# A change to a kernel

A Trainium2 kernel in raw Bass. Each change is traced through the code before it is run; then its result is given, and at the end why.

## The inputs

From the reference program:

~~~python
kernel_name = 'mk_seq_preln_d1_jaxref_r8_4159b4'
~~~

The reference program's inputs, by name, type and shape:

~~~text
L0_attn_x: float32 [8, 256, 256]
L0_attn_log_decay: float32 [16]
L0_attn_Wq: float32 [256, 256]
L0_attn_Wk: float32 [256, 256]
L0_attn_Wv: float32 [256, 256]
L0_attn_Wo: float32 [256, 256]
L0_attn_Wg1: float32 [256, 16]
L0_attn_Wg2: float32 [16, 256]
L0_attn_norm_w: float32 [256]
L0_ffn_router_w: float32 [256, 8]
L0_ffn_gate_w: float32 [8, 256, 512]
L0_ffn_up_w: float32 [8, 256, 512]
L0_ffn_down_w: float32 [8, 512, 256]
~~~

## The kernel

This version passes the check below. Parts that the changes do not touch are left out, as marked.

~~~python
from contextlib import ExitStack
import concourse.bass as bass
from concourse import mybir
ALU = mybir.AluOpType
ACT = mybir.ActivationFunctionType
AX = mybir.AxisListType
F32 = mybir.dt.float32
BF16 = mybir.dt.bfloat16
I32 = mybir.dt.int32
U32 = mybir.dt.uint32
P = 128
EPS = 1e-5
class Tile:
    def __init__(self, pair, half):
        self.pair, self.half = pair, half
    def index(self):
        return self.pair * 2 + self.half
    def later(self, n):
        return Tile(self.pair + (self.half + n) // 2, (self.half + n) % 2)
    def known(self):
        return isinstance(self.pair, int)
def lightning_block(nc, x, log_decay, wq, wk, wv, wo, wg1, wg2, norm_w, router_w, gate_w, up_w, down_w, out):
    B, N, D = x.shape
    H = log_decay.shape[0]
    HD = D // H
    E, _, F = gate_w.shape
    T = B * N // P
    KC = D // P
    FC = F // P
    HPC = P // HD
    SLOTS = T + E - 1
    ROOM = B * N + P
    ROWS = E * ROOM + P
    GU = 2 * KC * F
    EW = GU + FC * D
    REST = D + 2
    ROW = D + REST
    SKIP = 1 << 20
    assert N == 2 * P and D == 2 * P and F == 512 and H * HD == D and HD == 16
    x_rows = x.rearrange("b n d -> (b n) d")
    out_rows = out.rearrange("b n d -> (b n) d")
    sorted_rows = nc.dram_tensor("sorted_rows", (ROWS, ROW), F32, kind="Internal").ap()
    with ExitStack() as ctx:
        def sb(name, shape, dt=F32):
            return ctx.enter_context(nc.sbuf_tensor(name, shape, dt))
        def ps(name):
            return ctx.enter_context(nc.psum_tensor(name, [P, 512], F32))
        sems = {}
        def sem(name):
            if name not in sems:
                sems[name] = ctx.enter_context(nc.semaphore(name))
            return sems[name]
        w_exp = sb("w_exp", [P, E * EW])
        w_qkvg = sb("w_qkvg", [P, KC, 4 * D])
        w_o = sb("w_o", [P, KC, D])
        w_g1T = sb("w_g1T", [HD, D])
        w_g2 = sb("w_g2", [HD, D])
        w_r = sb("w_r", [P, KC, E])
        nw = sb("nw", [P, KC])
# ... lines 60 to 62 left out
        same_head = sb("same_head", [P, P])
        neg_half = sb("neg_half", [P, H])
        parity = sb("parity", [P, 2])
        ld_row = sb("ld_row", [P, H])
        ld_exp = sb("ld_exp", [P, D])
        ld_col = sb("ld_col", [P, KC])
        dist = sb("dist", [P, P])
        ahead = sb("ahead", [P, P])
        behind = sb("behind", [P, 1])
        decay = sb("decay", [P, H, P])
        k_decay = sb("k_decay", [P, D])
        q_decay = sb("q_decay", [P, KC, P])
        desc = sb("desc", [P, E])
        base = sb("base", [P, E])
        pad_row = sb("pad_row", [P, ROW])
        xin = [sb(f"xin{i}", [P, D]) for i in range(2)]
        xn = [sb(f"xn{i}", [P, D]) for i in range(2)]
# ... lines 80 to 84 left out
        qk = [sb(f"qk{i}", [P, 2 * D]) for i in range(2)]
        vx = [sb(f"vx{i}", [P, H // 2, 2, 2 * HD]) for i in range(2)]
        tg = [sb(f"tg{i}", [P, D]) for i in range(2)]
        qkT = [sb(f"qkT{i}", [P, 2 * KC, P]) for i in range(2)]
        q_blocks = [sb(f"q_blocks{i}", [P, KC, HPC, P]) for i in range(2)]
        kd = sb("kd", [P, D])
        qd = sb("qd", [P, KC, P])
# ... lines 92 to 148 left out
        tok_u = [sb(f"tok_u{i}", [P, 1], U32) for i in range(2)]
        xsT = [sb(f"xsT{i}", [P, KC, P]) for i in range(2)]
        hT = [probs[:, FC * i:FC * (i + 1), :] for i in range(2)]
        sg = [probs[:, FC * (i + 2):FC * (i + 3), :].rearrange("p c t -> p (c t)") for i in range(2)]
        hh = [q_blocks[i][:, 0, 0:FC, :].rearrange("p c t -> p (c t)") for i in range(2)]
        yo = [sb(f"yo{i}", [P, D]) for i in range(2)]
        PJ0, PJ1, TR, XT, SC0, SC1, OT, M = [ps(n) for n in ("PJ0", "PJ1", "TR", "XT", "SC0", "SC1", "OT", "M")]
        SC = [SC0, SC1]
        def v_heads(buf, c):
            pairs = HPC // 2
            flat = buf[:, c * pairs:(c + 1) * pairs, :, :].rearrange("p j a b -> p j (a b)")
            both = flat.rearrange("p j (a b) -> p j b a", a=4)[:, :, :, 0:4:3]
            return both.rearrange("p j b a -> p j a b")
        block = ctx.enter_context(nc.Block())
        def ready(eng, name, tile, per=1, extra=0):
            eng.wait_ge(sem(name), tile.index() * per + per + extra)
        def settle(eng):
            eng.sem_inc(sem("waited"), 1)
        def landed(eng, name, tile, n=1):
            eng.wait_ge(sem(f"{name}{tile.half}"), tile.pair * 16 * n + 16 * n)
        def freed(eng, name, tile, back=2, per=1, at=None):
            n = (tile.index() - back) * per + (per if at is None else at)
            if isinstance(n, int) and n <= 0:
                return
            eng.wait_ge(sem(name), n)
        def run_steps(eng, step, lo, hi):
            n = lo
            while n < hi:
                if n == 4:
                    with eng.Fori(2, (T - 2) // 2) as pair:
                        for half in range(2):
                            step(Tile(pair, half), None)
                    n = T - 2
                else:
                    step(Tile(n // 2, n % 2), n)
                    n += 1
        def valid(tile, n, shift):
            return n is None or 0 <= n + shift < T
        def pipeline(eng, parts):
            def step(tile, n):
                for part, shift in parts:
                    if valid(tile, n, shift):
                        part(tile.later(shift))
            run_steps(eng, step, -2, T + 2)
        def expert_pipeline(eng, parts):
            def step(s, n):
                for part, shift in parts:
                    if n is None or 0 <= n + shift < SLOTS:
                        part(s.later(shift))
            for n in range(-1, 4):
                step(Tile(n // 2, n % 2), n)
            with eng.Fori(2, (SLOTS - 1) // 2) as pair:
                step(Tile(pair, 0), None)
                step(Tile(pair, 1), None)
            for n in (SLOTS - 1, SLOTS):
                step(Tile(n // 2, n % 2), n)
        @block.sync
        def _(sp):
            for i, w in enumerate((wq, wk)):
                sp.dma_start(w_qkvg[:, :, i * D:(i + 1) * D], w.rearrange("(c p) e -> p c e", p=P)).then_inc(sem("w_qk_in"), 16)
            def load_x(t):
                freed(sp, "ln1", t)
                sp.dma_start(xin[t.half][:, :], x_rows[bass.ds(t.index() * P, P), :]).then_inc(sem(f"x_in{t.half}"), 16)
            def load_residual(t):
                if not (t.known() and t.index() < 2):
                    sp.wait_ge(sem(f"sorted{t.half}"), t.pair * 16)
                sp.dma_start(pay[t.half][:, D:2 * D], x_rows[bass.ds(t.index() * P, P), :]).then_inc(sem(f"res_in{t.half}"), 16)
            def load_expert(t):
                e = bass.ds(t.pair, 1)
                if t.half == 0:
                    for i, w in enumerate((gate_w, up_w)):
                        sp.dma_start(w_exp[:, bass.ds(t.pair * EW + i * KC * F, KC * F)].rearrange("p (c f) -> p c f", c=KC),
                                     w[e, :, :].rearrange("a (c p) f -> p (a c) f", p=P)).then_inc(sem("w_exp"), 16)
                else:
                    sp.dma_start(w_exp[:, bass.ds(t.pair * EW + GU, FC * D)].rearrange("p (c d) -> p c d", c=FC),
                                 down_w[e, :, :].rearrange("a (c p) d -> p (a c) d", p=P)).then_inc(sem("w_exp"), 16)
            pipeline(sp, [(load_x, 2), (load_residual, -1), (load_expert, 0)])
            sp.wait_ge(sem("pad"), 2)
            sp.wait_ge(sem("fill_row"), 1)
            for e in range(E):
                r = nc.sync.value_load(fill_row[0:1, e:e + 1], min_val=0, max_val=E * ROOM - P)
                sp.dma_start(sorted_rows[bass.ds(r, P), :], pad_row[:, :]).then_inc(sem("filled"), 16)
            sp.wait_ge(sem("filled"), 16 * E)
            sp.wait_ge(sem("spare_filled"), 16)
            sp.wait_ge(sem("sorted0"), 16 * (T // 2))
            sp.wait_ge(sem("sorted1"), 16 * (T // 2))
            sp.wait_ge(sem("slot_row"), 1)
            def row_of(s):
                return nc.sync.value_load(slot_row[0:1, bass.ds(s.index(), 1)], min_val=0, max_val=E * ROOM)
            def load_xs(s):
                r = row_of(s)
                freed(sp, "xsT_ps", s)
                sp.dma_start(xs[s.half][:, :], sorted_rows[bass.ds(r, P), 0:D]).then_inc(sem(f"xs_in{s.half}"), 16)
            def load_rest(s):
                r = row_of(s)
                freed(sp, "yo", s)
                sp.dma_start(rest[s.half][:, :], sorted_rows[bass.ds(r, P), D:ROW]).then_inc(sem(f"rest_in{s.half}"), 16)
            expert_pipeline(sp, [(load_xs, 1), (load_rest, -1)])
        @block.gpsimd
        def _(pool):
            pool.dma_start(ld_row[:, :], log_decay.rearrange("(a h) -> a h", a=1).broadcast_to([P, H])).then_inc(sem("ld_in"), 16)
            nc.gpsimd.memset(ident[:], 0.0).then_inc(sem("zeroed"), 1)
            pool.wait_ge(sem("zeroed"), 1)
            nc.gpsimd.affine_select(out=ident[:], in_=ident[:], compare_op=ALU.not_equal, fill=1.0, base=0,
                                    pattern=[[-1, P]], channel_multiplier=1).then_inc(sem("ident"), 1)
            for i in range(2):
                nc.gpsimd.memset(q_blocks[i][:], 0.0).then_inc(sem("q_zeroed"), 1)
                nc.gpsimd.memset(vx[i][:], 0.0).then_inc(sem("v_zeroed"), 1)
            nc.gpsimd.iota(dist[:], pattern=[[1, P]], base=0, channel_multiplier=-1,
                           allow_small_or_imprecise_dtypes=True).then_inc(sem("dist"), 1)
            nc.gpsimd.iota(ahead[:], pattern=[[1, P]], base=1, channel_multiplier=0,
                           allow_small_or_imprecise_dtypes=True).then_inc(sem("dist"), 1)
            nc.gpsimd.iota(behind[:], pattern=[[0, 1]], base=P - 1, channel_multiplier=-1,
                           allow_small_or_imprecise_dtypes=True).then_inc(sem("dist"), 1)
            pool.wait_ge(sem("dist"), 1)
            nc.gpsimd.tensor_scalar(dist[:], dist[:], 0.0, None, ALU.max).then_inc(sem("dist"), 1)
            nc.gpsimd.memset(same_head[:], 1.0).then_inc(sem("sh"), 1)
            blocks = same_head[:].rearrange("p (h d) -> p h d", d=HD)
            pool.wait_ge(sem("sh"), 1)
            nc.gpsimd.affine_select(out=blocks, in_=blocks, compare_op=ALU.is_ge, fill=0.0, base=0,
                                    pattern=[[-HD, HPC], [0, HD]], channel_multiplier=1).then_inc(sem("sh"), 1)
            pool.wait_ge(sem("sh"), 2)
            nc.gpsimd.affine_select(out=blocks, in_=blocks, compare_op=ALU.is_ge, fill=0.0, base=HD - 1,
                                    pattern=[[HD, HPC], [0, HD]], channel_multiplier=-1).then_inc(sem("sh"), 1)
            nc.gpsimd.memset(neg_half[:], -0.5).then_inc(sem("neg_half"), 1)
            nc.gpsimd.memset(ones_bf[:], 1.0).then_inc(sem("ones"), 1)
            pool.wait_ge(sem("ones"), 1)
            nc.gpsimd.affine_select(out=upper[:], in_=ones_bf[:], compare_op=ALU.is_gt, fill=0.0, base=0,
                                    pattern=[[1, P]], channel_multiplier=-1).then_inc(sem("ones"), 1)
            nc.gpsimd.memset(seen[:], 0.0).then_inc(sem("ones"), 1)
            nc.gpsimd.iota(desc[:], pattern=[[-1, E]], base=E, channel_multiplier=0,
                           allow_small_or_imprecise_dtypes=True).then_inc(sem("ones"), 1)
            nc.gpsimd.iota(base[:], pattern=[[ROOM, E]], base=0, channel_multiplier=0,
                           allow_small_or_imprecise_dtypes=True).then_inc(sem("ones"), 1)
            nc.gpsimd.iota(tok[:], pattern=[[0, 1]], base=0, channel_multiplier=1).then_inc(sem("tok"), 1)
            nc.gpsimd.iota(steps[:], pattern=[[0, E], [P, T]], base=0, channel_multiplier=0,
                           allow_small_or_imprecise_dtypes=True).then_inc(sem("consts"), 1)
            nc.gpsimd.memset(zero_row[:], 0.0).then_inc(sem("consts"), 1)
            nc.gpsimd.iota(slot_no[:], pattern=[[1, SLOTS], [0, E]], base=0, channel_multiplier=0,
                           allow_small_or_imprecise_dtypes=True).then_inc(sem("consts"), 1)
            nc.gpsimd.iota(woff_e[:], pattern=[[EW, E]], base=0, channel_multiplier=0,
                           allow_small_or_imprecise_dtypes=True).then_inc(sem("consts"), 1)
            nc.gpsimd.memset(pad_row[:, 0:ROW - 1], 0.0).then_inc(sem("pad"), 1)
            nc.gpsimd.memset(pad_row[:, ROW - 1:ROW].bitcast(I32), SKIP).then_inc(sem("pad"), 1)
            pool.wait_ge(sem("decay_exp"), H)
            nc.gpsimd.affine_select(out=decay[:], in_=decay[:], compare_op=ALU.is_ge, fill=0.0, base=0,
                                    pattern=[[0, H], [1, P]], channel_multiplier=-1).then_inc(sem("decay"), 1)
            pool.wait_ge(sem("pad"), 2)
            pool.dma_start(sorted_rows[E * ROOM:ROWS, :], pad_row[:, :]).then_inc(sem("spare_filled"), 16)
            def decays(t):
                if t.half == 0:
                    ready(pool, "qk_silu", t)
                    pool.wait_ge(sem("k_decay"), 1)
                    if not (t.known() and t.index() == 0):
                        pool.wait_ge(sem("state_ps"), t.pair)
                    nc.gpsimd.tensor_tensor(kd[:], qk[0][:, D:2 * D], k_decay[:], ALU.mult).then_inc(sem("kd"), 1)
                else:
                    ready(pool, "qkT", t)
                    pool.wait_ge(sem("q_decay"), KC)
                    if not (t.known() and t.index() == 1):
                        freed(pool, "pv", t, per=4)
                    nc.gpsimd.tensor_tensor(qd[:], qkT[1][:, 0:KC, :], q_decay[:], ALU.mult).then_inc(sem("qd"), 1)
            def inverse_root(t, dst, mid, src, scale, eps, name):
                nc.gpsimd.tensor_scalar(mid, src, scale, eps, ALU.mult, ALU.add).then_inc(sem(name + "_sum"), 1)
                ready(pool, name + "_sum", t)
                settle(pool)
                nc.gpsimd.tensor_tensor(dst, mid, neg_half[:, 0:dst.shape[1]], ALU.pow).then_inc(sem(name), 1)
            def ln1_root(t):
                ready(pool, "ln1_mv", t)
                freed(pool, "ln1", t)
                settle(pool)
                inverse_root(t, rs1[t.half][:], ve1[t.half][:], mv1[t.half][:, 1:2], 1.0, EPS, "ln1_rs")
            def ln2_root(t):
                ready(pool, "ln2_mv", t)
                freed(pool, "x2n", t)
                settle(pool)
                inverse_root(t, rs2[t.half][:], ve2[t.half][:], mv2[t.half][:, 1:2], 1.0, EPS, "ln2_rs")
            def sort(t):
                if t.known() and t.index() < 2:
                    pool.wait_ge(sem("tok"), 1)
                else:
                    pool.wait_ge(sem(f"sorted{t.half}"), t.pair * 16)
                    ready(pool, "tok", t)
                settle(pool)
                nc.gpsimd.tensor_copy(pay[t.half][:, ROW - 1:ROW].bitcast(I32), tok[:]).then_inc(sem("tok_in"), 1)
                ready(pool, "tok_in", t)
                settle(pool)
                nc.gpsimd.tensor_scalar(tok[:], tok[:], float(P), None, ALU.add).then_inc(sem("tok"), 1)
                ready(pool, "pos", t)
                settle(pool)
                pool.indirect_dma_start(out=sorted_rows, out_offset=bass.IndirectOffsetOnAxis(ap=pos[t.half][:, 0:1], axis=0),
                                        in_=pay[t.half][:, :], in_offset=None).then_inc(sem(f"sorted{t.half}"), 16)
            pool.wait_ge(sem("neg_half"), 1)
            pipeline(pool, [(ln1_root, 2), (decays, 1), (sort, -2), (ln2_root, -1)])
            def store(s):
                ready(pool, "yo", s)
                settle(pool)
                pool.indirect_dma_start(out=out_rows, out_offset=bass.IndirectOffsetOnAxis(ap=tok_u[s.half][:, 0:1], axis=0),
                                        in_=yo[s.half][:, :], in_offset=None, bounds_check=B * N - 1,
                                        oob_is_err=False).then_inc(sem(f"stored{s.half}"), 16)
            with pool.Fori(0, SLOTS // 2) as pair:
                store(Tile(pair, 0))
                store(Tile(pair, 1))
            store(Tile(SLOTS // 2, 0))
            pool.wait_ge(sem("stored0"), 16 * (SLOTS // 2 + 1))
            pool.wait_ge(sem("stored1"), 16 * (SLOTS // 2))
        @block.scalar
        def _(act):
            with nc.allow_non_contiguous_dma("4,096 numbers, once"):
                act.dma_start(w_g1T[:, :], wg1.rearrange("d k -> k d")).then_inc(sem("w_g12_in"), 16)
            act.dma_start(w_g2[:, :], wg2).then_inc(sem("w_g12_in"), 16)
            act.dma_start(w_qkvg[:, :, 2 * D:3 * D], wv.rearrange("(c p) e -> p c e", p=P)).then_inc(sem("w_v_in"), 16)
            act.dma_start(w_o[:, :, :], wo.rearrange("(c p) e -> p c e", p=P)).then_inc(sem("w_o_in"), 16)
            with nc.allow_non_contiguous_dma("256 numbers, once"):
                act.dma_start(nw[:, :], norm_w.rearrange("(c p) -> p c", p=P)).then_inc(sem("w_o_in"), 16)
            act.dma_start(w_r[:, :, :], router_w.rearrange("(c p) e -> p c e", p=P)).then_inc(sem("w_r_in"), 16)
            act.wait_ge(sem("ld_in"), 16)
            act.wait_ge(sem("dist"), 4)
            for h in range(H):
                nc.scalar.activation(decay[:, h, :], dist[:], ACT.Exp, scale=ld_row[:, h:h + 1]).then_inc(sem("decay_exp"), 1)
            nc.scalar.activation(ld_exp[:].rearrange("p (h d) -> p h d", d=HD),
                                 ld_row[:].rearrange("p (h a) -> p h a", a=1).broadcast_to([P, H, HD]), ACT.Copy).then_inc(sem("ld_exp"), 1)
            act.wait_ge(sem("ld_exp"), 1)
            nc.scalar.activation(k_decay[:], ld_exp[:], ACT.Exp, scale=behind[:, 0:1]).then_inc(sem("k_decay"), 1)
            act.wait_ge(sem("w_g_ps"), 1)
            nc.scalar.activation(w_qkvg[:, :, 3 * D:4 * D], M[:, :].rearrange("p (c e) -> p c e", c=KC), ACT.Copy).then_inc(sem("w_g"), 1)
            act.wait_ge(sem("ld_T"), KC)
            for c in range(KC):
                nc.scalar.activation(ld_col[:, c:c + 1], TR[:, c * P:c * P + 1], ACT.Copy).then_inc(sem("ld_col"), 1)
            act.wait_ge(sem("ld_col"), KC)
            for c in range(KC):
                nc.scalar.activation(q_decay[:, c, :], ahead[:], ACT.Exp, scale=ld_col[:, c:c + 1]).then_inc(sem("q_decay"), 1)
            def xT_out(t):
                ready(act, "xT_ps", t)
                freed(act, "vg_ps", t)
                nc.scalar.activation(xT[t.half][:].rearrange("p c t -> p (c t)"), XT[:, 0:D], ACT.Copy).then_inc(sem("xT"), 1)
            def oT_out(t):
                ready(act, "pv", t, 4)
                freed(act, "o_turned", t)
                nc.scalar.activation(oT[t.half][:].rearrange("p c t -> p (c t)"), OT[:, 0:D], ACT.Copy).then_inc(sem("oT"), 1)
            def onT_out(t):
                ready(act, "on_turned", t)
                freed(act, "attn_ps", t)
                nc.scalar.activation(onT[t.half][:].rearrange("p c t -> p (c t)"), XT[:, 0:D], ACT.Copy).then_inc(sem("onT"), 1)
            def qk_silu(t):
                ready(act, "qk_ps", t)
                freed(act, "qkT_ps", t)
                if t.half == 0:
                    if not (t.known() and t.index() == 0):
                        act.wait_ge(sem("kd"), t.pair)
                nc.scalar.activation(qk[t.half][:, :], PJ0[:, :], ACT.Silu).then_inc(sem("qk_silu"), 1)
            def v_silu(t):
                ready(act, "vg_ps", t)
                freed(act, "pv", t, per=4)
                if t.known() and t.index() < 2:
                    act.wait_ge(sem("v_zeroed"), 2)
                for c in range(KC):
                    nc.scalar.activation(v_heads(vx[t.half], c),
                                         PJ1[:, c * P:(c + 1) * P].rearrange("p (j a b) -> p j a b", a=2, b=HD),
                                         ACT.Silu).then_inc(sem("v"), 1)
                freed(act, "og", t)
                nc.scalar.activation(tg[t.half][:], PJ1[:, D:2 * D], ACT.Tanh,
                                     scale=0.5).then_inc(sem("tg"), 1)
            def qkT_out(t):
                ready(act, "qkT_ps", t)
                freed(act, "scored", t, per=4)
                if t.half == 1 and not (t.known() and t.index() == 1):
                    act.wait_ge(sem("qd"), t.pair)
                if t.known() and t.index() == 0:
                    act.wait_ge(sem("parity"), 2)
                if t.known() and t.index() < 2:
                    act.wait_ge(sem("q_zeroed"), 2)
                for j in range(HPC // 2):
                    r = slice(32 * j, 32 * j + 32)
                    for a in range(2):
                        nc.scalar.activation(q_blocks[t.half][r, :, 2 * j + a, :], TR[r, 0:D].rearrange("p (c t) -> p c t", c=KC),
                                             ACT.Copy, scale=parity[r, a:a + 1])
                lo = KC if t.half == 0 else 0
                nc.scalar.activation(qkT[t.half][:, lo:, :].rearrange("p c t -> p (c t)"), TR[:, lo * P:], ACT.Copy).then_inc(sem("qkT"), 1)
            def square(t):
                ready(act, "og", t)
                freed(act, "hsum", t)
                nc.scalar.activation(sq[t.half][:], og[t.half][:], ACT.Square).then_inc(sem("sq"), 1)
            def x2T_out(t):
                ready(act, "x2T_ps", t)
                freed(act, "logits_ps", t)
                nc.scalar.activation(x2T[t.half][:].rearrange("p c t -> p (c t)"), XT[:, D:2 * D], ACT.Copy).then_inc(sem("x2T"), 1)
            def logits_tanh(t):
                ready(act, "logits_ps", t)
                freed(act, "route", t)
                nc.scalar.activation(th[t.half][:], M[:, 0:E], ACT.Tanh, scale=0.5).then_inc(sem("th"), 1)
            pipeline(act, [(oT_out, -1), (xT_out, 1), (square, -1), (qk_silu, 1), (x2T_out, -2), (v_silu, 1),
                           (logits_tanh, -2), (qkT_out, 1), (onT_out, -1)])
            def xsT_out(s):
                ready(act, "xsT_ps", s)
                freed(act, "up_ps", s)
                nc.scalar.activation(xsT[s.half][:].rearrange("p c t -> p (c t)"), XT[:, 0:D], ACT.Copy).then_inc(sem("xsT"), 1)
            def h_silu(s):
                ready(act, "gate2_ps", s)
                freed(act, "hh", s)
                nc.scalar.activation(sg[s.half][:], SC0[:, :], ACT.Silu).then_inc(sem("sg"), 1)
            def hT_out(s):
                ready(act, "hT_ps", s)
                freed(act, "down_ps", s)
                nc.scalar.activation(hT[s.half][:].rearrange("p c t -> p (c t)"), TR[:, :], ACT.Copy).then_inc(sem("hT"), 1)
            expert_pipeline(act, [(hT_out, -1), (h_silu, 0), (xsT_out, 1)])
        @block.vector
        def _(dve):
            dve.wait_ge(sem("w_o_in"), 32)
            for c in range(KC):
                nc.vector.tensor_scalar(w_o[:, c, :], w_o[:, c, :], nw[:, c:c + 1], 3.0 / 8.0, ALU.mult, ALU.mult).then_inc(sem("w_o"), 1)
            def layer_norm(t, src, st, mv, name):
                nc.vector.bn_stats(st[t.half][:], src).then_inc(sem(name + "_st"), 1)
                ready(dve, name + "_st", t)
                settle(dve)
                nc.vector.bn_aggr(mv[t.half][:], st[t.half][:]).then_inc(sem(name + "_mv"), 1)
            def scale_rows(t, src, dst, mv, rs, name, done):
                ready(dve, name + "_rs", t)
                nc.vector.tensor_scalar(dst, src, mv[t.half][:, 0:1], rs[t.half][:, 0:1],
                                        ALU.subtract, ALU.mult).then_inc(sem(done), 1)
            def ln1(t):
                landed(dve, "x_in", t)
                freed(dve, "ln1_rs", t)
                layer_norm(t, xin[t.half][:], st1, mv1, "ln1")
            def ln1_rows(t):
                freed(dve, "xT_ps", t)
                scale_rows(t, xin[t.half][:], xn[t.half][:], mv1, rs1, "ln1", "ln1")
            def gate(t):
                ready(dve, "o_turned", t)
                ready(dve, "tg", t)
                freed(dve, "on", t)
                nc.vector.scalar_tensor_tensor(out=og[t.half][:], in0=tg[t.half][:], scalar=1.0,
                                               in1=M[:, 0:D], op0=ALU.add, op1=ALU.mult).then_inc(sem("og"), 1)
            def apply_decay(g):
                def part(t):
                    dve.wait_ge(sem("scored"), t.index() * 4 + g + 1)
                    freed(dve, "pv", t, back=1, per=4, at=g + 1)
                    if t.known() and t.index() == 0:
                        dve.wait_ge(sem("decay"), 1)
                    nc.vector.tensor_tensor(probs[:, 4 * g:4 * g + 4, :].rearrange("p h c -> p (h c)"), SC[g % 2][:, :],
                                            decay[:, 4 * g:4 * g + 4, :].rearrange("p h c -> p (h c)"), ALU.mult).then_inc(sem("probs"), 1)
                return part
            def state_out(t):
                if t.half == 0:
                    dve.wait_ge(sem("state_ps"), t.pair + 1)
                    if not (t.known() and t.index() == 0):
                        dve.wait_ge(sem("pv"), t.pair * 8)
                    nc.vector.tensor_tensor(state[:], OT[:, D:2 * D].rearrange("p (c e) -> p c e", c=KC),
                                            same_head[:].rearrange("p (a e) -> p a e", a=1).broadcast_to([P, KC, P]),
                                            ALU.mult).then_inc(sem("state"), 1)
            def head_sums(t):
                p = t.half
                ready(dve, "sq", t)
                freed(dve, "hroot", t)
                nc.vector.tensor_reduce(hsum[p][:], sq[p][:].rearrange("p (h d) -> p h d", d=HD), AX.X,
                                        ALU.add).then_inc(sem("hsum"), 1)
                ready(dve, "hsum", t)
                nc.vector.tensor_scalar(hmean[p][:], hsum[p][:], 1.0 / HD, 4 * EPS, ALU.mult, ALU.add).then_inc(sem("hmean"), 1)
                ready(dve, "hmean", t)
                nc.vector.tensor_scalar(hbits[p][:], hmean[p][:].bitcast(U32), 1, None, ALU.logical_shift_right).then_inc(sem("hbits"), 1)
                ready(dve, "hbits", t)
                nc.vector.tensor_scalar(hguess[p][:], hbits[p][:], -1.0, float(0x5F3759DF), ALU.mult, ALU.add).then_inc(sem("hguess"), 1)
            def square_root1(t):
                p = t.half
                ready(dve, "hguess", t)
                y = hguess[p][:].bitcast(F32)
                nc.vector.tensor_tensor(hsq[p][:], y, y, ALU.mult).then_inc(sem("hsq1"), 1)
            def times_mean1(t):
                p = t.half
                ready(dve, "hsq1", t)
                nc.vector.scalar_tensor_tensor(out=hstep[p][:], in0=hsq[p][:], scalar=-0.5, in1=hmean[p][:],
                                               op0=ALU.mult, op1=ALU.mult).then_inc(sem("hstep1"), 1)
            def root1(t):
                p = t.half
                ready(dve, "hstep1", t)
                nc.vector.scalar_tensor_tensor(out=hfirst[p][:], in0=hstep[p][:], scalar=1.5, in1=hguess[p][:].bitcast(F32),
                                               op0=ALU.add, op1=ALU.mult).then_inc(sem("hfirst"), 1)
            def square_root2(t):
                p = t.half
                ready(dve, "hfirst", t)
                nc.vector.tensor_tensor(hsq[p][:], hfirst[p][:], hfirst[p][:], ALU.mult).then_inc(sem("hsq2"), 1)
            def times_mean2(t):
                p = t.half
                ready(dve, "hsq2", t)
                nc.vector.tensor_tensor(hstep[p][:], hsq[p][:], hmean[p][:], ALU.mult).then_inc(sem("hstep2"), 1)
            def polynomial(t):
                p = t.half
                ready(dve, "hstep2", t)
                nc.vector.scalar_tensor_tensor(out=hpoly[p][:], in0=hstep[p][:], scalar=-10.0 / 3.0, in1=hstep[p][:],
                                               op0=ALU.add, op1=ALU.mult).then_inc(sem("hpoly"), 1)
            def root2(t):
                p = t.half
                ready(dve, "hpoly", t)
                freed(dve, "on", t)
                nc.vector.scalar_tensor_tensor(out=hroot[p][:], in0=hpoly[p][:], scalar=5.0, in1=hfirst[p][:],
                                               op0=ALU.add, op1=ALU.mult).then_inc(sem("hroot"), 1)
            def normalise(t):
                ready(dve, "hroot", t)
                freed(dve, "on_turned", t)
                nc.vector.tensor_tensor(on[t.half][:].rearrange("p (h d) -> p h d", d=HD),
                                        og[t.half][:].rearrange("p (h d) -> p h d", d=HD),
                                        hroot[t.half][:].rearrange("p (h a) -> p h a", a=1).broadcast_to([P, H, HD]),
                                        ALU.mult).then_inc(sem("on"), 1)
            def residual_ln2(t):
                ready(dve, "attn_ps", t)
                landed(dve, "res_in", t)
                res = pay[t.half][:, D:2 * D]
                nc.vector.tensor_tensor(res, res, M[:, D:2 * D], ALU.add).then_inc(sem("x1"), 1)
                ready(dve, "x1", t)
                freed(dve, "ln2_rs", t)
                layer_norm(t, res, st2, mv2, "ln2")
            def ln2_rows(t):
                scale_rows(t, pay[t.half][:, D:2 * D], pay[t.half][:, 0:D], mv2, rs2, "ln2", "x2n")
# ... lines 562 to 576 left out
            def place(t):
                p = t.half
                ready(dve, "rank_ps", t)
                nc.vector.tensor_tensor(rank[p][:], M[:, 16:16 + E], base[:], ALU.add).then_inc(sem("rank"), 1)
                nc.vector.tensor_tensor(seen[:], seen[:], mask[p][:], ALU.add).then_inc(sem("seen"), 1)
                ready(dve, "rank", t)
# ... lines 583 to 585 left out
                ready(dve, "posf", t)
                if not (t.known() and t.index() < 2):
                    dve.wait_ge(sem(f"sorted{p}"), t.pair * 16)
                nc.vector.tensor_copy(pos[p][:], posf[p][:]).then_inc(sem("pos"), 1)
            dve.wait_ge(sem("ones"), 5)
            dve.wait_ge(sem("sh"), 3)
            for a in range(2):
                nc.vector.tensor_reduce(parity[:, a:a + 1], same_head[:, HD * a:P:2 * HD], AX.X, ALU.add).then_inc(sem("parity"), 1)
            first_roots = [(square_root1, -1), (times_mean1, -1), (root1, -1)]
            roots = [(square_root2, -1), (times_mean2, -1), (polynomial, -1), (root2, -1)]
            pipeline(dve, [(ln1, 2), (ln2_rows, -2), (gate, -1), (ln1_rows, 2), (apply_decay(0), 0), (head_sums, -1),
                           *first_roots, (apply_decay(1), 0), (state_out, 0), *roots, (apply_decay(2), 0), (choose, -2), (normalise, -1),
                           (apply_decay(3), 0), (place, -2), (residual_ln2, -1)])
            links = [0]
            def link(ins):
                links[0] += 1
                ins.then_inc(sem("table_step"), 1)
                dve.wait_ge(sem("table_step"), links[0])
            dve.wait_ge(sem("counts_ps"), 1)
            dve.wait_ge(sem("consts"), 4)
            link(nc.vector.tensor_copy(cnt[:], M[0:1, 32:32 + E]))
            link(nc.vector.tensor_tensor(fill_f[:], cnt[:], base[0:1, :], ALU.add))
            nc.vector.tensor_copy(fill_row[:], fill_f[:]).then_inc(sem("fill_row"), 1)
            link(nc.vector.tensor_tensor(over[:], cnt[:].rearrange("p (e a) -> p e a", a=1).broadcast_to([1, E, T]), steps[:], ALU.is_gt))
            link(nc.vector.tensor_reduce(need[:], over[:], AX.X, ALU.add))
            link(nc.vector.tensor_tensor_scan(last[:], need[:], zero_row[:], 0.0, ALU.add, ALU.add))
            link(nc.vector.tensor_tensor(first[:], last[:], need[:], ALU.subtract))
            def over_slots(row):
                return row.rearrange("p (a e) -> p a e", a=1).broadcast_to([1, SLOTS, E])
            link(nc.vector.tensor_tensor(t_ge[:], slot_no[:], over_slots(first[:]), ALU.is_ge))
            link(nc.vector.tensor_tensor(t_in[:], slot_no[:], over_slots(last[:]), ALU.is_lt))
            link(nc.vector.tensor_tensor(t_own[:], t_ge[:], t_in[:], ALU.mult))
            link(nc.vector.tensor_tensor(t_row[:], slot_no[:], over_slots(first[:]), ALU.subtract))
            link(nc.vector.tensor_scalar(t_row2[:], t_row[:], float(P), float(-E * ROOM), ALU.mult, ALU.add))
            link(nc.vector.tensor_tensor(t_row[:], t_row2[:], over_slots(base[0:1, :]), ALU.add))
            link(nc.vector.tensor_tensor(t_val[:], t_row[:], t_own[:], ALU.mult))
            link(nc.vector.tensor_reduce(r_sum[:], t_val[:], AX.X, ALU.add))
            nc.vector.tensor_scalar(slot_row[:], r_sum[:], float(E * ROOM), None, ALU.add).then_inc(sem("slot_row"), 1)
            link(nc.vector.tensor_tensor(t_wt[:], t_own[:], over_slots(woff_e[:]), ALU.mult))
            link(nc.vector.tensor_reduce(w_sum[:], t_wt[:], AX.X, ALU.add))
            nc.vector.tensor_copy(slot_w[:], w_sum[:]).then_inc(sem("slot_w"), 1)
            def hidden(s):
                ready(dve, "up_ps", s)
                ready(dve, "sg", s)
                freed(dve, "hT_ps", s)
                nc.vector.tensor_tensor(hh[s.half][:], sg[s.half][:], SC1[:, :], ALU.mult).then_inc(sem("hh"), 1)
            def combine(s):
                ready(dve, "down_ps", s)
                landed(dve, "rest_in", s)
                if not (s.known() and s.index() < 2):
                    dve.wait_ge(sem(f"stored{s.half}"), s.pair * 16)
                nc.vector.tensor_copy(tok_u[s.half][:], rest[s.half][:, D + 1:D + 2].bitcast(U32)).then_inc(sem("tok_u"), 1)
                ready(dve, "tok_u", s)
                nc.vector.scalar_tensor_tensor(out=yo[s.half][:], in0=M[:, 0:D], scalar=rest[s.half][:, D:D + 1],
                                               in1=rest[s.half][:, 0:D], op0=ALU.mult, op1=ALU.add).then_inc(sem("yo"), 1)
            expert_pipeline(dve, [(hidden, 0), (combine, -1)])
        @block.tensor
        def _(pe):
            pe.wait_ge(sem("ident"), 1)
            pe.wait_ge(sem("ld_exp"), 1)
            for c in range(KC):
                nc.tensor.transpose(TR[:, c * P:(c + 1) * P], ld_exp[:, c * P:(c + 1) * P], ident[:]).then_inc(sem("ld_T"), 1)
            pe.wait_ge(sem("w_g12_in"), 32)
            for c in range(KC):
                ins = nc.tensor.matmul(M[:, c * D:(c + 1) * D], w_g1T[:, c * P:(c + 1) * P], w_g2[:, :], start=True, stop=True)
            ins.then_inc(sem("w_g_ps"), 1)
            def x_turn(t):
                ready(pe, "ln1", t)
                freed(pe, "onT", t, back=3)
                for c in range(KC):
                    ins = nc.tensor.transpose(XT[:, c * P:(c + 1) * P], xn[t.half][:, c * P:(c + 1) * P], ident[:])
                ins.then_inc(sem("xT_ps"), 1)
            def qk_proj(t):
                ready(pe, "xT", t)
                freed(pe, "qk_silu", t, back=1)
                if t.known() and t.index() == 0:
                    pe.wait_ge(sem("w_qk_in"), 32)
                for c in range(KC):
                    ins = nc.tensor.matmul(PJ0[:, :], xT[t.half][:, c, :], w_qkvg[:, c, 0:2 * D], start=(c == 0), stop=(c == KC - 1))
                ins.then_inc(sem("qk_ps"), 1)
            def vg_proj(t):
                freed(pe, "tg", t, back=1)
                if t.known() and t.index() == 0:
                    pe.wait_ge(sem("w_v_in"), 16)
                    pe.wait_ge(sem("w_g"), 1)
                for c in range(KC):
                    ins = nc.tensor.matmul(PJ1[:, :], xT[t.half][:, c, :], w_qkvg[:, c, 2 * D:4 * D], start=(c == 0), stop=(c == KC - 1))
                ins.then_inc(sem("vg_ps"), 1)
            def qk_turn(t):
                ready(pe, "qk_silu", t)
                freed(pe, "qkT", t, back=1)
                if t.known() and t.index() == 0:
                    pe.wait_ge(sem("ld_col"), KC)
                for c in range(2 * KC):
                    ins = nc.tensor.transpose(TR[:, c * P:(c + 1) * P], qk[t.half][:, c * P:(c + 1) * P], ident[:])
                ins.then_inc(sem("qkT_ps"), 1)
            def score(g):
                def part(t):
                    if g == 0:
                        ready(pe, "qkT", t)
                    freed(pe, "probs", t, back=1, per=4, at=g + 3)
                    c, h = g // 2, 4 * (g % 2)
                    nc.tensor.matmul(SC[g % 2][:, :], qkT[t.half][:, KC + c, :],
                                     q_blocks[t.half][:, c, h:h + 4, :].rearrange("p h c -> p (h c)"),
                                     start=True, stop=True).then_inc(sem("scored"), 1)
                return part
            def state_product(t):
                if t.half == 0:
                    pe.wait_ge(sem("kd"), t.pair + 1)
                    ready(pe, "v", t, KC)
                    freed(pe, "oT", t, back=1)
                    for c in range(KC):
                        ins = nc.tensor.matmul(OT[:, D + c * P:D + (c + 1) * P], kd[:, c * P:(c + 1) * P], v_heads(vx[0], c),
                                               start=True, stop=True)
                    ins.then_inc(sem("state_ps"), 1)
            def pv(g):
                def part(t):
                    c = g // 2
                    if g == 0:
# ... lines 705 to 707 left out
                        if t.half == 1:
                            pe.wait_ge(sem("qd"), t.pair + 1)
                    if t.half == 1 and g % 2 == 0:
                        nc.tensor.matmul(OT[:, c * P:(c + 1) * P], state[:, c, :], qd[:, c, :], start=True, stop=False,
                                         skip_group_check=True)
                    pe.wait_ge(sem("probs"), t.index() * 4 + g + 1)
                    for a in range(2):
                        for j in (2 * (g % 2), 2 * (g % 2) + 1):
                            head = c * HPC + 2 * j + a
                            ins = nc.tensor.matmul(OT[32 * j:32 * j + 32, c * P:(c + 1) * P], vx[t.half][:, c * HPC // 2 + j, a, :],
                                                   probs[:, head, :], start=(a == 0 and t.half == 0), stop=(a == 1),
                                                   skip_group_check=True)
                    ins.then_inc(sem("pv"), 1)
                return part
            def o_turn(t):
                ready(pe, "oT", t)
                freed(pe, "x1", t, back=1)
                for c in range(KC):
                    ins = nc.tensor.transpose(M[:, c * P:(c + 1) * P], oT[t.half][:, c, :], ident[:])
                ins.then_inc(sem("o_turned"), 1)
            def on_turn(t):
                ready(pe, "on", t)
                freed(pe, "x2T", t, back=1)
                ready(pe, "xT", t.later(2)) if not (t.known() and t.index() >= T - 2) else None
                for c in range(KC):
                    ins = nc.tensor.transpose(XT[:, c * P:(c + 1) * P], on[t.half][:, c * P:(c + 1) * P], ident[:])
                ins.then_inc(sem("on_turned"), 1)
            def attn_out(t):
                ready(pe, "onT", t)
                freed(pe, "rank", t, back=1)
                if t.known() and t.index() == 0:
                    pe.wait_ge(sem("w_o"), KC)
                for c in range(KC):
                    ins = nc.tensor.matmul(M[:, D:2 * D], onT[t.half][:, c, :], w_o[:, c, :], start=(c == 0), stop=(c == KC - 1))
                ins.then_inc(sem("attn_ps"), 1)
            def x2_turn(t):
                ready(pe, "x2n", t)
                if not (t.known() and t.index() >= T - 3):
                    ready(pe, "xT", t.later(3))
                else:
                    ready(pe, "onT", t)
                for c in range(KC):
                    ins = nc.tensor.transpose(XT[:, D + c * P:D + (c + 1) * P], pay[t.half][:, c * P:(c + 1) * P], ident[:])
                ins.then_inc(sem("x2T_ps"), 1)
            def logits(t):
                ready(pe, "x2T", t)
                if not (t.known() and t.index() == T - 1):
                    ready(pe, "og", t.later(1))
                if t.known() and t.index() == 0:
                    pe.wait_ge(sem("w_r_in"), 16)
                for c in range(KC):
                    ins = nc.tensor.matmul(M[:, 0:E], x2T[t.half][:, c, :], w_r[:, c, :], start=(c == 0), stop=(c == KC - 1))
                ins.then_inc(sem("logits_ps"), 1)
            def ranks(t):
                ready(pe, "mask", t)
                freed(pe, "seen", t, back=1)
                nc.tensor.matmul(M[:, 16:16 + E], upper[:], mask[t.half][:], start=True, stop=False)
                nc.tensor.matmul(M[:, 16:16 + E], ones_bf[:], seen[:], start=False, stop=True).then_inc(sem("rank_ps"), 1)
            pipeline(pe, [(x_turn, 1), (score(0), 0), (o_turn, -1), (qk_proj, 1), (score(1), 0), (state_product, 0),
                          (x2_turn, -2), (vg_proj, 1), (logits, -2), (qk_turn, 1), (score(2), 0), (pv(0), 0),
                          (score(3), 0), (ranks, -2), (pv(1), 0), (on_turn, -1), (pv(2), 0), (attn_out, -1), (pv(3), 0)])
# ... lines 769 to 773 left out
            def weights_of(s):
                settle(pe)
                return nc.tensor.value_load(slot_w[0:1, bass.ds(s.index(), 1)], min_val=0, max_val=(E - 1) * EW)
            def xs_turn(s):
                landed(pe, "xs_in", s)
                freed(pe, "xsT", s, back=1)
                for c in range(KC):
                    ins = nc.tensor.transpose(XT[:, c * P:(c + 1) * P], xs[s.half][:, c * P:(c + 1) * P], ident[:])
                ins.then_inc(sem("xsT_ps"), 1)
            def gate2(s):
                ready(pe, "xsT", s)
                freed(pe, "sg", s, back=1)
                w = weights_of(s)
                for c in range(KC):
                    ins = nc.tensor.matmul(SC0[:, :], xsT[s.half][:, c, :], w_exp[:, bass.ds(w + c * F, F)],
                                           start=(c == 0), stop=(c == KC - 1))
                ins.then_inc(sem("gate2_ps"), 1)
            def up2(s):
                freed(pe, "hh", s, back=1)
                w = weights_of(s)
                for c in range(KC):
                    ins = nc.tensor.matmul(SC1[:, :], xsT[s.half][:, c, :], w_exp[:, bass.ds(w + (KC + c) * F, F)],
                                           start=(c == 0), stop=(c == KC - 1))
                ins.then_inc(sem("up_ps"), 1)
            def h_turn(s):
                ready(pe, "hh", s)
                freed(pe, "hT", s, back=1)
                for c in range(FC):
                    ins = nc.tensor.transpose(TR[:, c * P:(c + 1) * P], hh[s.half][:, c * P:(c + 1) * P], ident[:])
                ins.then_inc(sem("hT_ps"), 1)
            def down(s):
                ready(pe, "hT", s)
                freed(pe, "yo", s, back=1)
                w = weights_of(s)
                for c in range(FC):
                    ins = nc.tensor.matmul(M[:, 0:D], hT[s.half][:, c, :], w_exp[:, bass.ds(w + GU + c * D, D)],
                                           start=(c == 0), stop=(c == FC - 1))
                ins.then_inc(sem("down_ps"), 1)
            expert_pipeline(pe, [(gate2, 0), (h_turn, -1), (up2, 0), (xs_turn, 1), (down, -1)])
_INS = ["L0_attn_x", "L0_attn_log_decay", "L0_attn_Wq", "L0_attn_Wk", "L0_attn_Wv", "L0_attn_Wo", "L0_attn_Wg1",
        "L0_attn_Wg2", "L0_attn_norm_w", "L0_ffn_router_w", "L0_ffn_gate_w", "L0_ffn_up_w", "L0_ffn_down_w"]
def kernel(**inputs):
# ... lines 816 to 820 left out
    for name in _INS:
        a = np.ascontiguousarray(inputs[name])
        arrays[f"in_{name}"] = a
        args.append(nc.dram_tensor(f"in_{name}", a.shape, mybir.dt.from_np(a.dtype), kind="ExternalInput").ap())
    out = nc.dram_tensor("out", inputs["L0_attn_x"].shape, F32, kind="ExternalOutput").ap()
    lightning_block(nc, *args, out)
    r = run_bass_kernel_spmd(nc, [arrays], core_ids=[0])
    return r.results[0]["out"]
~~~

## The check

Each version is built for the chip and then run in the instruction-level simulator with its race detector on. The run must end, and the outputs must be finite and agree with the reference within bounds. A version can fail by a data race, a semaphore race, a deadlock, NaN or inf, wrong values, a read of memory that it has not written, or a refusal by the build. The simulator fills memory that was never written with NaN and refuses most reads of bytes that still belong to an earlier tile.

## Change 1, to the kernel above

~~~diff
--- before.py
+++ after.py
@@ -251,9 +251,7 @@
             pool.wait_ge(sem("zeroed"), 1)
             nc.gpsimd.affine_select(out=ident[:], in_=ident[:], compare_op=ALU.not_equal, fill=1.0, base=0,
                                     pattern=[[-1, P]], channel_multiplier=1).then_inc(sem("ident"), 1)
-            for i in range(2):
-                nc.gpsimd.memset(q_blocks[i][:], 0.0).then_inc(sem("q_zeroed"), 1)
-                nc.gpsimd.memset(vx[i][:], 0.0).then_inc(sem("v_zeroed"), 1)
+            nc.gpsimd.memset(neg_half[:], -0.5).then_inc(sem("neg_half"), 1)
             nc.gpsimd.iota(dist[:], pattern=[[1, P]], base=0, channel_multiplier=-1,
                            allow_small_or_imprecise_dtypes=True).then_inc(sem("dist"), 1)
             nc.gpsimd.iota(ahead[:], pattern=[[1, P]], base=1, channel_multiplier=0,
@@ -262,6 +260,9 @@
                            allow_small_or_imprecise_dtypes=True).then_inc(sem("dist"), 1)
             pool.wait_ge(sem("dist"), 1)
             nc.gpsimd.tensor_scalar(dist[:], dist[:], 0.0, None, ALU.max).then_inc(sem("dist"), 1)
+            for i in range(2):
+                nc.gpsimd.memset(q_blocks[i][:], 0.0).then_inc(sem("q_zeroed"), 1)
+                nc.gpsimd.memset(vx[i][:], 0.0).then_inc(sem("v_zeroed"), 1)
             nc.gpsimd.memset(same_head[:], 1.0).then_inc(sem("sh"), 1)
             blocks = same_head[:].rearrange("p (h d) -> p h d", d=HD)
             pool.wait_ge(sem("sh"), 1)
@@ -270,7 +271,6 @@
             pool.wait_ge(sem("sh"), 2)
             nc.gpsimd.affine_select(out=blocks, in_=blocks, compare_op=ALU.is_ge, fill=0.0, base=HD - 1,
                                     pattern=[[HD, HPC], [0, HD]], channel_multiplier=-1).then_inc(sem("sh"), 1)
-            nc.gpsimd.memset(neg_half[:], -0.5).then_inc(sem("neg_half"), 1)
             nc.gpsimd.memset(ones_bf[:], 1.0).then_inc(sem("ones"), 1)
             pool.wait_ge(sem("ones"), 1)
             nc.gpsimd.affine_select(out=upper[:], in_=ones_bf[:], compare_op=ALU.is_gt, fill=0.0, base=0,
@@ -290,11 +290,6 @@
                            allow_small_or_imprecise_dtypes=True).then_inc(sem("consts"), 1)
             nc.gpsimd.memset(pad_row[:, 0:ROW - 1], 0.0).then_inc(sem("pad"), 1)
             nc.gpsimd.memset(pad_row[:, ROW - 1:ROW].bitcast(I32), SKIP).then_inc(sem("pad"), 1)
-            pool.wait_ge(sem("decay_exp"), H)
-            nc.gpsimd.affine_select(out=decay[:], in_=decay[:], compare_op=ALU.is_ge, fill=0.0, base=0,
-                                    pattern=[[0, H], [1, P]], channel_multiplier=-1).then_inc(sem("decay"), 1)
-            pool.wait_ge(sem("pad"), 2)
-            pool.dma_start(sorted_rows[E * ROOM:ROWS, :], pad_row[:, :]).then_inc(sem("spare_filled"), 16)
             def decays(t):
                 if t.half == 0:
                     ready(pool, "qk_silu", t)
@@ -338,8 +333,16 @@
                 settle(pool)
                 pool.indirect_dma_start(out=sorted_rows, out_offset=bass.IndirectOffsetOnAxis(ap=pos[t.half][:, 0:1], axis=0),
                                         in_=pay[t.half][:, :], in_offset=None).then_inc(sem(f"sorted{t.half}"), 16)
+            def more_constants(t):
+                if not (t.known() and t.index() == 0):
+                    return
+                    pool.wait_ge(sem("decay_exp"), H)
+                    nc.gpsimd.affine_select(out=decay[:], in_=decay[:], compare_op=ALU.is_ge, fill=0.0, base=0,
+                                            pattern=[[0, H], [1, P]], channel_multiplier=-1).then_inc(sem("decay"), 1)
+                    pool.wait_ge(sem("pad"), 2)
+                    pool.dma_start(sorted_rows[E * ROOM:ROWS, :], pad_row[:, :]).then_inc(sem("spare_filled"), 16)
             pool.wait_ge(sem("neg_half"), 1)
-            pipeline(pool, [(ln1_root, 2), (decays, 1), (sort, -2), (ln2_root, -1)])
+            pipeline(pool, [(ln1_root, 2), (more_constants, 2), (decays, 1), (sort, -2), (ln2_root, -1)])
             def store(s):
                 ready(pool, "yo", s)
                 settle(pool)
@@ -363,11 +366,11 @@
                 act.dma_start(nw[:, :], norm_w.rearrange("(c p) -> p c", p=P)).then_inc(sem("w_o_in"), 16)
             act.dma_start(w_r[:, :, :], router_w.rearrange("(c p) e -> p c e", p=P)).then_inc(sem("w_r_in"), 16)
             act.wait_ge(sem("ld_in"), 16)
+            nc.scalar.activation(ld_exp[:].rearrange("p (h d) -> p h d", d=HD),
+                                 ld_row[:].rearrange("p (h a) -> p h a", a=1).broadcast_to([P, H, HD]), ACT.Copy).then_inc(sem("ld_exp"), 1)
             act.wait_ge(sem("dist"), 4)
             for h in range(H):
                 nc.scalar.activation(decay[:, h, :], dist[:], ACT.Exp, scale=ld_row[:, h:h + 1]).then_inc(sem("decay_exp"), 1)
-            nc.scalar.activation(ld_exp[:].rearrange("p (h d) -> p h d", d=HD),
-                                 ld_row[:].rearrange("p (h a) -> p h a", a=1).broadcast_to([P, H, HD]), ACT.Copy).then_inc(sem("ld_exp"), 1)
             act.wait_ge(sem("ld_exp"), 1)
             nc.scalar.activation(k_decay[:], ld_exp[:], ACT.Exp, scale=behind[:, 0:1]).then_inc(sem("k_decay"), 1)
             act.wait_ge(sem("w_g_ps"), 1)
~~~

### Trace

1. The diff, hunk by hunk.
 - Pool set-up, first hunk: the `q_blocks`/`vx` memsets (`q_zeroed`, `v_zeroed`) leave this place; the `neg_half` memset arrives.
 - Second hunk: those four memsets reappear after the `dist` clamp and before `same_head`.
 - Third hunk: the old `neg_half` memset is deleted.
 - Fourth hunk: `wait_ge(decay_exp, H)`, the `affine_select` on `decay` (inc `decay`), `wait_ge(pad, 2)` and the DMA of `pad_row` into `sorted_rows[E * ROOM:ROWS]` (inc `spare_filled`) are deleted from set-up.
 - Fifth hunk: a new part `more_constants` holds those four statements and joins the Pool pipeline as `(more_constants, 2)`, after `ln1_root`.
 - Sixth hunk: on ScalarE the `ld_exp` Copy moves above `wait_ge(dist, 4)` and the `decay` Exp loop.

2. `neg_half` moved earlier. The writer increments `neg_half` once, and `pool.wait_ge(sem("neg_half"), 1)` still stands before the pipeline. The reader, `inverse_root`, runs only inside the pipeline. The earlier place has no input. Closed by that wait.

3. The `q_blocks` and `vx` memsets moved later. Does any reader or partial writer get ahead of them? `qkT_out` writes `q_blocks` and for tiles 0 and 1 waits `q_zeroed` at 2; `v_silu` for tiles 0 and 1 waits `v_zeroed` at 2. Each semaphore still gets exactly two increments, one per `i`. The PE reads of `q_blocks` come after `qkT`, and of `vx` after `v`. The moved memsets wait on nothing, and their neighbours are the `dist` clamp and the `same_head` memset, in different buffers. Closed.

4. `dist` on Pool. Its increments are three iotas plus the clamp, total 4, unchanged; ScalarE waits for 4 before reading `dist`, `ahead` and `behind`. The clamp's own wait at 1 is untouched by the reorder.

5. `ld_exp` on ScalarE. The moved Copy reads `ld_row`, which arrives with `ld_in`; `act.wait_ge(sem("ld_in"), 16)` stands just above it. It writes `ld_exp` only. Its readers are `k_decay`, after `act.wait_ge(sem("ld_exp"), 1)`, and the PE transposes, after `pe.wait_ge(sem("ld_exp"), 1)`. `decay_exp` still counts H = 16. The move merely lets the PE start sooner: the transposes into `TR` wait `ident` and `ld_exp`, and nothing uses `TR` before them. Closed.

6. `more_constants`. Its body, as indented:
 `if not (t.known() and t.index() == 0):`
 `    return`
 `    pool.wait_ge(sem("decay_exp"), H)`
 `    nc.gpsimd.affine_select(out=decay[:], ...).then_inc(sem("decay"), 1)`
 and then the `pad` wait and the `spare_filled` DMA, at the same indentation as `return`.
 Which call emits these four statements? Pool step n = -2 calls the part with shift 2, `valid` at index 0: tile.later(2) is Tile(0, 0), known and index 0. The condition is `not True`, so the `if` body is skipped, and the function ends with nothing emitted. At n = -1 the tile index is 1: the condition holds and `return` leaves at once. In the `Fori` the pair is not an int, `known()` is False, and `return` leaves again. In the other unrolled steps that call the part the known tiles have index above 0 and return. The four statements sit after a `return` in the same block, so they are unreachable for every tile.

7. What those statements provided. Nothing else printed increments `decay`: the only `then_inc(sem("decay"), 1)` is the dead one. The same holds for `spare_filled`. The left-out lines include constants and `choose`/`place` pieces, but both deleted increments had a single printed source, and it is now dead.

8. Who waits on `decay`? In `apply_decay(g)` on VectorE: `if t.known() and t.index() == 0: dve.wait_ge(sem("decay"), 1)`. The part `apply_decay(0)` has shift 0. At step n = 0, VectorE runs `ln1` for tile 2, skips `ln2_rows` (index -2) and `gate` (index -1), runs `ln1_rows` for tile 2, then reaches `apply_decay(0)` for tile 0. `scored` must reach 0·4 + 0 + 1 = 1. The `freed` on `pv` asks for (0 - 1)·4 + 1 = -3 and emits nothing. Then `decay >= 1` is demanded, while the value stays 0. VectorE stops.

9. Does `scored` reach 1, so that the stop lies really at `decay`? It needs `qkT` for tile 0, which comes from ScalarE with `parity` at 2 (VectorE emits that before the pipeline) and `q_zeroed` at 2. Both arrive. The stop holds either way.

10. The rest of the machine. PE at tile 0: `score(0)` and `score(1)` ask `probs` at -1 and 0, so nothing; `score(2)` asks `probs` at (0 - 1)·4 + 5 = 1, which VectorE never gives. PE stops there. Pool gets through tile 2 of `ln1_root`, since `ln1` for tile 2 ran, and stops when it needs `ln1_mv` for tile 3 or the sort of tile 0. ScalarE runs out of `xT_ps` and `pv`. SP stops at `freed(sp, "ln1", ...)` or a `sorted` wait.

11. A second, later consequence: SP's `sp.wait_ge(sem("spare_filled"), 16)` would also never be met, so the expert phase could not load. It lies behind the first stop.

12. Could a race or NaN come before? The un-masked `decay` would be read only after the wait that never passes, so the missing mask yields no wrong value. No reordered access in steps 2 to 5 lost its wait.

13. Weighing. The moves of `neg_half`, the zeroing memsets and `ld_exp` all close on their semaphores. The dead code after `return` removes the only increments of `decay` and `spare_filled`; VectorE blocks on the first of them at tile 0, on every schedule. The forecast is a deadlock, met well before any output is written. The change reads as an intended deferral with a misplaced indentation, not as a stub.

Verdict before the run: it deadlocks (chance of passing: 2 in 100).

### Result

The version deadlocked.

~~~text
DeadlockException: Deadlock detected!
simulate(): machine quiescent with 11 timeline(s) still parked — deadlock:
  The program has branches, so an instruction said to be still to come may never run.
  Core 0: DVE is stuck at I-1388 (TensorTensor, kernel.py:491): decay (Sem193) is 0 and must be >= 1. Nothing found on this core adds to it.
  Core 0: PL is stuck at I-611 (EventSemaphore, just before kernel.py:307): ln1_mv (Sem131) is 3 and must be >= 4. DVE I-1405 (BNStatsAggregate, kernel.py:467) would add 1, but comes 11 instructions after I-1388, where DVE is stuck; 4 more instructions would add to it.
  Core 0: PE is stuck at I-2287 (Matmult, kernel.py:691): probs (Sem194) is 0 and must be >= 1. DVE I-1388 (TensorTensor, kernel.py:491) would add 1, but DVE is stuck at it; 31 more instructions would add to it.
  Core 0: SP is stuck at I-70 (DMACopy, kernel.py:211): ln1 (Sem103) is 3 and must be >= 4. DVE I-1411 (TensorScalarPtr, kernel.py:470) would add 1, but comes 15 instructions after I-1388, where DVE is stuck; 4 more instructions would add to it.
  Core 0: ACT is stuck at I-964 (Activation, kernel.py:391): pv (Sem145) is 0 and must be >= 4. PE I-2294 (Matmult, kernel.py:720) would add 1, but comes 5 instructions after I-2287, where PE is stuck; 31 more instructions would add to it.
~~~

## Trying a fix

Steps 6 to 8 of the trace found this fault: `decay (Sem193) is 0 and must be >= 1`, with no adder found, because the body of `more_constants` stands behind its `return`. The repair must emit that body for tile 0, which also restores `spare_filled`; inverting the guard keeps the deferral.

~~~diff
--- before.py
+++ after.py
@@ -335,6 +335,5 @@
                                         in_=pay[t.half][:, :], in_offset=None).then_inc(sem(f"sorted{t.half}"), 16)
             def more_constants(t):
-                if not (t.known() and t.index() == 0):
-                    return
+                if t.known() and t.index() == 0:
                     pool.wait_ge(sem("decay_exp"), H)
                     nc.gpsimd.affine_select(out=decay[:], in_=decay[:], compare_op=ALU.is_ge, fill=0.0, base=0,
~~~

Only step -2 reaches index 0, so `decay` gains 1 and `spare_filled` gains 16, once each. Pool then waits for `decay_exp` at 16, which ScalarE supplies from `ld_in` and `dist` alone, so no cycle forms with the preceding `ln1_root`. The mask precedes every read of `decay`, and `pad` is complete before the DMA. The remaining risk is an ordering in a left-out line that the moved memsets or `ld_exp` copy disturb; it seems small. Chance of passing: 95 in 100.

The patched version passed the check.

The run confirms that the guarded body is emitted and both phases finish; the patched version was not run on a chip. The patch cures the fault and keeps the deferral and the other moves, which passed together, with none tested alone. It gives nothing up and adds no order beyond the moved body's own waits, and no other printed part has statements after its `return`.

## Why change 1 failed

The rule comes from the code and the message: a wait whose only increment is never emitted cannot end. Before the change, the Pool set-up issued the mask and the DMA unconditionally, ahead of the pipeline, so no guard could drop their increments. A chip would hang too (not run); the Trainium skill's page "Debugging Trainium Hangs" lists unsatisfiable semaphore waits as a cause.

The trace in hindsight. Step 6 decided it, by running the call for tile 0 and for the others; step 8 carried it to the first stop, and the message and the passing run bear both out.

Step 10 says "ScalarE runs out of `xT_ps` and `pv`", and that holds: neither would have come, since PE stops in step n = 0, before `x_turn(2)`. The message adds which came first: ACT stopped on `pv`, in `oT_out(0)`, the first part of step n = 1, before `xT_out(2)` asks for `xT_ps`. The message also settles that step's alternatives: Pool stopped at `ln1_mv` for tile 3, SP at `ln1`.

Step 7 looked only at printed lines; the message closes that doubt for `decay`. Step 3's claim on PE reads of `vx` leans partly on the left-out start of `pv`. The stop of step 11 was not reached in the failing run; the patched version passed that wait, since its check ran to the end.

To carry over. When set-up code is moved into a per-tile part behind a guard, run the guard for the one tile meant to pass and check by indentation that the statements, and every semaphore increment among them, are still emitted.
